# A change to a kernel

A Trainium2 kernel in raw Bass. Each change is traced through the code before it is run; then its result is given, and at the end why.

## The inputs

The reference program's inputs, by name, type and shape:

~~~text
x: float32 [32, 64, 512]
ctx_4096: float32 [32, 64, 512]
g_xattn: float32 [1]
g_ffn: float32 [1]
L0_xattn_Wq: float32 [4096, 512]
L0_xattn_Wk: float32 [1024, 512]
L0_xattn_Wv: float32 [1024, 512]
L0_xattn_Wd: float32 [512, 4096]
L0_ffn_qweight: int32 [512, 384]
L0_ffn_weight_scale: float32 [512, 1]
L0_ffn_weight_zero_point: float32 [512, 1]
L0_ffn_bias: float32 [512]
~~~

## The kernel

This version passes the check below. Parts that the changes do not touch are left out, as marked.

~~~python
from contextlib import ExitStack
import concourse.bass as bass
from concourse import mybir
F32 = mybir.dt.float32
F16 = mybir.dt.float16
BF16 = mybir.dt.bfloat16
I32 = mybir.dt.int32
ALU = mybir.AluOpType
ACT = mybir.ActivationFunctionType
AX = mybir.AxisListType
P = 128
B, S, D = 32, 64, 512
HEADS, GROUPS, DK = 32, 8, 128
HPG = HEADS // GROUPS
KC = D // P
TOKENS = B * S
BT = 512
BLOCKS = TOKENS // BT
TILES = BT // P
# ... lines 20 to 23 left out
HB = BT // 2
HK = D // 2
HI, LO = 0, 1
# ... lines 27 to 41 left out
NORMS = ((1, 0), (1, 1), (2, 0), (1, 2), (2, 1), (1, 3), (2, 2), (2, 3))
DVE_LO = (1, 3, 28, 29, 30, 31)
C0_DVE = (2, 3)
FFN_DVE = tuple(range(12, 16))
def build(nc, x, ctxT, wqT, wkT, wvT, wdT, g_x, g_f, qw, w_scale, w_zero, bias, out):
    with ExitStack() as stack:
# ... lines 48 to 51 left out
        def sem(name):
            return stack.enter_context(nc.semaphore(name))
# ... lines 54 to 57 left out
        kept_s = nc.dram_tensor("kept_s", [GROUPS, P, 2 * HPG * KC * DK], F16).ap()
# ... lines 59 to 61 left out
        raw_q = sb("raw_q", [P, 2, HPG, KC, DK])
        raw_kv = sb("raw_kv", [P, 4, KC, DK])
        raw_k = raw_kv[:, 0:2, :, :]
        raw_v = raw_kv[:, 2:4, :, :]
        raw_d = sb("raw_d", [P, 2, HPG, D])
# ... lines 67 to 69 left out
        wd = sb("wd", [P, 2, HPG, D], F16)
        q = sb("q", [P, 2, BPB, HALVES, HPG, HQ], F16)
# ... lines 72 to 74 left out
        sc = sb("sc", [P, HALVES, BPB, S])
        pr = sb("pr", [P, HALVES, BPB, 2, S], F16)
# ... lines 77 to 93 stand in the diff
        ff_rows = sb("ff_rows", [P, 3, D])
        ZERO_ROW, SCALE_ROW, BIAS_ROW = range(3)
        xn = sb("xn", [P, TILES, D])
        xh = sb("xh", [P, TILES, 2, D], F16)
        junk = sb("junk", [P, 2 * D], BF16)
# ... lines 99 to 104 stand in the diff
        ones = small[:, 0:1]
        odd = small[:, 1:3]
# ... lines 107 to 127 left out
        w_mul = sb("w_mul", [P, GROUPS + 1, 4])
# ... lines 129 to 136 left out
        py = [bank("py0"), bank("py1")]
# ... lines 138 to 145 left out
        def pair(name):
            return [sem(name + "0"), sem(name + "1")]
        wq_ld, wk_ld, wv_ld, wd_ld = pair("wq_ld"), pair("wk_ld"), pair("wv_ld"), pair("wd_ld")
# ... lines 149 to 155 stand in the diff
        r_mm, p1_ok, p5_ok, u2_ok = sem("r_mm"), sem("p1_ok"), sem("p5_ok"), sem("u2_ok")
        c11_ok, c12_ok, c22_ok = sem("c11_ok"), sem("c12_ok"), sem("c22_ok")
# ... lines 158 to 165 left out
        w_ss_ok, w_nm, w_exp_ok, w_mul_ok, w_pow_ok = [
            sem(s) for s in ("w_ss_ok", "w_nm", "w_exp_ok", "w_mul_ok", "w_pow_ok")]
# ... lines 168 to 171 left out
        wq_hi, wq_lo = sem("wq_hi"), sem("wq_lo")
        wk_hi, wk_lo = sem("wk_hi"), sem("wk_lo")
        wv_hi, wv_lo = sem("wv_hi"), sem("wv_lo")
        wd_hi, wd_lo = sem("wd_hi"), sem("wd_lo")
# ... lines 176 to 182 left out
        q_mm, q_hi, q_lo = sem("q_mm"), sem("q_hi"), sem("q_lo")
# ... lines 184 to 192 left out
        ffw_int, ffw_sum, ffw_ok, odd_ok = sem("ffw_int"), sem("ffw_sum"), sem("ffw_ok"), sem("odd_ok")
# ... lines 194 to 197 left out
        def wait(eng, s, count):
            if count > 0:
                eng.wait_ge(s, count)
# ... lines 201 to 212 left out
        def squares_done(s):
            return 4 + 6 * s if s < GROUPS else 4 + 6 * (GROUPS - 1) + 2
# ... lines 215 to 225 left out
        def wait_x_lo(eng, t):
            if t in DVE_LO:
                eng.wait_ge(xd_lo, DVE_LO.index(t) + 1)
# ... lines 229 to 234 left out
        FINAL = len(NORMS) - 1
        BY_PE = (0, 1, FINAL)
        def tile_count(t):
            return BY_PE.index(t // TILES) * TILES + t % TILES
        def transposed(eng, call):
            if call in BY_PE:
                eng.wait_ge(xT_ok, tile_count(TILES * (call + 1) - 1) + 1)
# ... lines 242 to 247 stand in the diff
        def pair_count(m, r):
            return 2 * (m - FIRST_FAST) + r + 1
        def run_count(m, r, i):
            return len(RUN) * (m - FIRST_FAST) + RUN.index((r, i)) + 1
        def deferred(n):
            return fast(n + 2)
        def half(bank):
            return bank[:, 0:HB]
        BANK_X, BANK_Y, BANK_Z = (pa[0], av[1]), (pa[1], pa[1]), (av[0], av[0])
        def quadrant(c, r, head, tokens):
# ... lines 258 to 274 stand in the diff
            eng.wait_ge(t12_ld, 16 * 16 * blocks)
            eng.wait_ge(t3_ld, 16 * 8 * blocks)
            eng.wait_ge(t4_ld, 16 * 8 * blocks)
        def ffn_of(n):
            g, tb = n % GROUPS, n // GROUPS
            if g == 3 and 0 < tb < BLOCKS - 1:
# ... lines 281 to 286 left out
        def _(sp):
            def load_qkv(g):
                par = g % 2
                if g >= 2:
                    sp.wait_ge(wq_hi, 4 * (g - 1))
                    sp.wait_ge(wq_lo, 4 * (g - 1))
                sp.dma_start(raw_q[:, par, :, :, :],
                             wqT[g].rearrange("p (h k n) -> p h k n", h=HPG, k=KC)).then_inc(wq_ld[par], 16)
                if g >= 2:
                    sp.wait_ge(wk_hi, g - 1)
                    sp.wait_ge(wk_lo, g - 1)
                sp.dma_start(raw_k[:, par, :, :], wkT[g].rearrange("p (k n) -> p k n", k=KC)).then_inc(wk_ld[par], 16)
                if g >= 2:
                    sp.wait_ge(wv_hi, g - 1)
                    sp.wait_ge(wv_lo, g - 1)
# ... lines 302 to 339 left out
            def back_d_last():
                sp.wait_ge(q_mm, 4 * (STEPS - 1))
# ... lines 342 to 349 left out
            def load_block(tb):
                wait(sp, stored, 16 * TILES * (tb - 2))
# ... lines 352 to 357 left out
            def transpose_norm(call, some):
                which, tb = NORMS[call]
                if which == 1:
                    wait(sp, q_mm, 4 * GROUPS * (tb - 1))
                    wait(sp, f_mm, TILES * (tb - 1))
                else:
                    sp.wait_ge(q_mm, 4 * GROUPS * (tb + 1))
                for t, c, i in some:
                    sp.wait_ge(x_hi, TILES * call + t + 1)
                    wait_x_lo(sp, TILES * call + t)
# ... lines 368 to 380 stand in the diff
                g, tb = n % GROUPS, n // GROUPS
                few = 4 if fast(n + 1) else 8
                if tb > 0 and g in (1, 2):
                    call = NORMS.index((2, tb - 1))
                    transpose_norm(call, transposes(call)[16 * (g - 1):16 * (g - 1) + few])
                if 0 < tb < BLOCKS - 1:
# ... lines 387 to 394 stand in the diff
                if tb > 0 and g in (1, 2):
                    call = NORMS.index((2, tb - 1))
# ... lines 397 to 427 stand in the diff
                        sp.dma_start(ff_raw[j::4, i, :], qw[word, rows, :]).then_inc(ff_ld, 16)
# ... lines 429 to 431 left out
            def store(t):
                if t in FFN_DVE:
                    sp.wait_ge(out_dve, FFN_DVE.index(t) + 1)
# ... lines 435 to 439 left out
            for half in range(2):
                sp.dma_start(raw_q[:, 0, 2 * half:2 * half + 2, :, :].rearrange("p h k n -> p (h k n)"),
                             wqT[0][:, half * 2 * D:(half + 1) * 2 * D]).then_inc(wq0_ld[half], 16)
# ... lines 443 to 453 left out
            for n in range(STEPS):
# ... lines 455 to 463 left out
                if g == 1 and tb + 1 < BLOCKS:
# ... lines 465 to 467 left out
                if tb == 0:
                    keep_d(g)
                    if g + 2 < GROUPS:
# ... lines 471 to 477 stand in the diff
                    back_d(n)
                transpose_rest(n)
                if m < STEPS:
                    duplicate_v(m)
# ... lines 482 to 493 stand in the diff
        @block.gpsimd
        def _(pool):
# ... lines 496 to 513 left out
            def weight_lo(out, raw, hi, scale, done):
                nonlocal scaled
                scaled += 1
                pool.tensor_scalar(raw, raw, scale, None, ALU.mult).then_inc(w_scaled, 1)
                pool.wait_ge(w_scaled, scaled)
                pool.tensor_tensor(out, raw, hi, ALU.subtract).then_inc(done, 1)
            def split_wd(g, h):
                pool.wait_ge(wd_hi, 4 * g + h + 1)
                weight_lo(wd[:, LO, h, :], raw_d[:, g % 2, h, :], wd[:, HI, h, :], w_mul[:, g + 1, 3:4], wd_lo)
            def split_wk(g):
                pool.wait_ge(wk_hi, g + 1)
                pool.wait_ge(wk_lo, g)
                weight_lo(wk[:, g % 2, LO, :, :], raw_k[:, g % 2, :, :], wk[:, g % 2, HI, :, :], w_mul[:, g, 1:2], wk_lo)
            def split_wv(g):
                pool.wait_ge(wv_hi, g + 1)
                pool.wait_ge(wv_lo, g)
# ... lines 530 to 534 left out
            def ln_rstd(call):
# ... lines 536 to 542 left out
                for i in range(3):
                    y = rs[:, i, :]
                    chained(pool.tensor_tensor(rs_t[:, :], y, y, ALU.mult))
                    chained(pool.tensor_tensor(rs_t[:, :], rs_t[:, :], half_var[:, :], ALU.mult))
                    chained(pool.tensor_scalar(rs_t[:, :], rs_t[:, :], 1.5, 1.0 if i < 2 else XN_SCALE,
# ... lines 548 to 555 stand in the diff
                pool.tensor_tensor(a21, a11, a21, ALU.subtract).then_inc(s_mix, 1)
                pool.wait_ge(s_mix, 4 * g + 2)
                pool.tensor_tensor(a11, a22, a11, ALU.subtract).then_inc(s_mix, 1)
# ... lines 559 to 565 stand in the diff
                wait_x_lo(pool, TILES * (call + 1) - 1)
                b11, b21 = xn[:, 0:2, 0:HK], xn[:, 0:2, HK:D]
                b12, b22 = xn[:, 2:4, 0:HK], xn[:, 2:4, HK:D]
                pool.tensor_tensor(b12, b12, b11, ALU.subtract).then_inc(t_mix, 1)
                pool.wait_ge(t_mix, done + 1)
                pool.tensor_tensor(b22, b22, b12, ALU.subtract).then_inc(t_mix, 1)
                pool.wait_ge(t_mix, done + 2)
# ... lines 573 to 579 stand in the diff
                    pool.wait_ge(row_ok, 3)
                pool.wait_ge(xn_ok, TILES * NORMS.index((2, t // TILES)) + t % TILES + 1)
                pool.tensor_tensor(acc(t), acc(t), ff_rows[:, BIAS_ROW, :], ALU.add).then_inc(xb_ok, 1)
            def ffn_add(t):
# ... lines 584 to 586 left out
                pool.tensor_tensor(acc(t), acc(t), part, ALU.add).then_inc(out_pool, 1)
            pool.wait_ge(const_ok, 1 + HPG)
# ... lines 589 to 591 left out
            for n in range(STEPS):
                g, tb = n % GROUPS, n // GROUPS
                call = norm_of(n)
# ... lines 595 to 602 stand in the diff
                        mixed_lo(mix_of(n), t)
                if call is not None:
                    ln_rstd(call)
                if ffn_of(n) is not None and fast(n + 1):
# ... lines 607 to 632 left out
        def _(act):
# ... lines 634 to 715 left out
            def ln_hi(t, summed):
# ... lines 717 to 723 left out
                at = NORMS[call][1] * TILES + t % TILES
                act.activation(xh[:, t % TILES, HI, :], xn[:, t % TILES, :], ACT.Copy,
                               accum_out=x_sum[:, at:at + 1] if summed else None).then_inc(x_hi, 1)
            def ln_out(t):
                act.wait_ge(xT_mm, tile_count(t) + 1)
                par = NORMS[t // TILES][1] % 2
                at = t % TILES * P
# ... lines 731 to 738 left out
            def p_transposed(n, p):
                act.wait_ge(pT_mm, 2 * n + p + 1)
                act.copy(pT[:, :, :, p * HQ:(p + 1) * HQ],
                         pp[:, :].bitcast(F16).rearrange("p (b h s) -> p b h s", b=BPB, h=HPG)).then_inc(pT_ok, 1)
            def av_part(n, j):
                act.wait_ge(av_mm, 4 * n + j + 1)
                for bb in range(2):
                    at = (2 * j + bb) * S
# ... lines 747 to 750 left out
            def copy_p1(m, r):
                act.wait_ge(r_mm, run_count(m, r, 1))
                wait(act, quad_lo, 3 * (pair_count(m, r) - 3) + 1)
                act.copy(p1[:, r, :], half(BANK_X[r])).then_inc(p1_ok, 1)
            def copy_p5(m, r):
                act.wait_ge(r_mm, run_count(m, r, 5))
                wait(act, quad_lo, 3 * (pair_count(m, r) - 2) + 2)
                act.copy(p5, half(BANK_Y[r])).then_inc(p5_ok, 1)
            def copy_u2(m, r):
                act.wait_ge(r_mm, run_count(m, r, 6))
                wait(act, quad_lo, 3 * (pair_count(m, r) - 1))
# ... lines 762 to 765 left out
            def hi_11(m, r):
                quad_hi(c11_ok, pair_count(m, r), r, 0, 0, p1[:, r, :]).then_inc(quad_hi_ok, 1)
            def hi_22(m, r):
                quad_hi(c22_ok, pair_count(m, r), r, 1, 1, p5).then_inc(quad_hi_ok, 1)
            def hi_12(m, r):
# ... lines 771 to 798 stand in the diff
            squares_q(0, 0)
# ... lines 800 to 819 left out
            for n in range(STEPS):
# ... lines 821 to 831 left out
                if fast(m):
# ... lines 833 to 843 left out
                    p_part(n, 1)
# ... lines 845 to 852 stand in the diff
                    hi_21(m, 1)
# ... lines 854 to 858 left out
                    if g in (5, 6) and tb + 1 < BLOCKS:
# ... lines 860 to 900 left out
                av_part(n, 0)
# ... lines 902 to 909 stand in the diff
                    squares_d(2, 0)
                    squares_d(2, 1)
                if g in (5, 6) and tb + 1 < BLOCKS:
                    split_ctx(tb + 1, (0, 1) if g == 5 else (2, 3))
                av_part(n, 2)
                if prep:
                    for h in range(HPG):
# ... lines 917 to 942 left out
        def _(dve):
# ... lines 944 to 959 left out
            def weight_scale(s, cols):
                powers_of_two(pp[:, cols], w_exp[:, cols], w_pow[:, s, cols], w_mul[:, s, cols],
                              w_nm, w_exp_ok, w_mul_ok, w_pow_ok, scale_count(s, cols.start))
# ... lines 963 to 975 left out
            def block_factors(tb):
# ... lines 977 to 983 left out
                at = slice(tb * GROUPS, (tb + 1) * GROUPS)
# ... lines 985 to 989 left out
            def lo_part(out, in0, scale, hi, done):
                dve.scalar_tensor_tensor(out=out, in0=in0, scalar=scale, in1=hi,
                                         op0=ALU.mult, op1=ALU.subtract).then_inc(done, 1)
# ... lines 993 to 1010 left out
            def add_11(m, r):
                dve.wait_ge(r_mm, run_count(m, r, 2))
                dve.wait_ge(p1_ok, pair_count(m, r))
                dve.tensor_tensor(p1[:, r, :], half(BANK_Z[r]), p1[:, r, :], ALU.add).then_inc(c11_ok, 1)
            def add_22(m, r):
                dve.wait_ge(r_mm, run_count(m, r, 7))
                dve.wait_ge(p5_ok, pair_count(m, r))
                dve.tensor_tensor(p5, half(BANK_X[r]), p5, ALU.add).then_inc(c22_ok, 1)
            def add_12(m, r):
                dve.wait_ge(r_mm, run_count(m, r, 3))
                dve.wait_ge(u2_ok, pair_count(m, r))
                dve.tensor_tensor(u2, half(BANK_Y[r]), u2, ALU.add).then_inc(c12_ok, 1)
            def quad_low(m, r, at, head, tokens, part):
                dve.wait_ge(quad_hi_ok, 3 * pair_count(m, r) - 3 + at)
# ... lines 1025 to 1033 left out
                quad_low(m, r, 3, 0, 1, u2)
            def lo_21(m, r):
# ... lines 1036 to 1046 stand in the diff
            def v_part(m):
                dve.wait_ge(v_hi, m + 1)
                lo_part(v_nat[:, :, LO, :], pa[1][:, :].rearrange("p (t n) -> p t n", t=TILES), K_SCALE,
                        v_nat[:, :, HI, :], v_lo)
            def scores(n, p):
                dve.wait_ge(s_mm, 2 * n + p + 1)
                dve.scalar_tensor_tensor(out=sc[:, p, :, 0:keys(p)], in0=(pp, ps)[p][:, 0:BPB * keys(p)].rearrange("p (b s) -> p b s", b=BPB),
                                         scalar=f_score[:, n:n + 1], in1=mask[:, :, S - keys(p):S].to_broadcast([P, BPB, keys(p)]),
                                         op0=ALU.mult, op1=ALU.add).then_inc(s_masked, 1)
# ... lines 1056 to 1061 left out
            def normalise(n, p):
                dve.wait_ge(exp_ok, 2 * n + p + 1)
                dve.tensor_reduce(row_sum[:, p, :], sc[:, p, :, 0:keys(p)], AX.X, ALU.add).then_inc(sum_ok, 1)
# ... lines 1065 to 1067 left out
                dve.scalar_tensor_tensor(out=sc[:, p, :, 0:keys(p)], in0=sc[:, p, :, 0:keys(p)], scalar=P_SCALE,
                                         in1=row_inv[:, p, :].unsqueeze(2).to_broadcast([P, BPB, keys(p)]),
                                         op0=ALU.mult, op1=ALU.mult).then_inc(norm_ok, 1)
# ... lines 1071 to 1074 left out
            def av_part(n, j):
                dve.wait_ge(av_hi, 4 * n + j + 1)
                for bb in range(2):
                    at = (2 * j + bb) * S
                    last = dve.scalar_tensor_tensor(
# ... lines 1080 to 1110 left out
            def ln_stats_of(call, pair):
                before = 4 * call + 2 * pair
                two = slice(pair, pair + 2)
# ... lines 1114 to 1118 left out
                dve.tensor_scalar(half_var[:, two], mv[:, two, 1], LN_EPS, -0.5, ALU.add, ALU.mult).then_inc(seed_ok, 1)
# ... lines 1120 to 1123 left out
                dve.tensor_scalar(rs[:, 0, two].bitcast(I32), rs_bits[:, two], -1.0, float(RSQRT_MAGIC),
                                  ALU.mult, ALU.add).then_inc(seed_ok, 1)
                dve.wait_ge(seed_ok, before + 4)
            def rstd_here(before, at):
# ... lines 1128 to 1133 left out
                for i in range(3):
# ... lines 1135 to 1137 left out
                    if i < 2:
                        chained(dve.scalar_tensor_tensor(out=rs[:, i + 1, at], in0=rs_u[:, at], scalar=1.5, in1=y,
                                                         op0=ALU.add, op1=ALU.mult))
                chained(dve.tensor_scalar(rs_u[:, at], rs_u[:, at], 1.5, XN_SCALE, ALU.add, ALU.mult))
                chained(dve.tensor_tensor(rstd[:, at], rs_u[:, at], rs[:, 2, at], ALU.mult))
            def ln_norm(t):
                call, at = t // TILES, t % TILES
                which, tb = NORMS[call]
                if 0 < call < len(NORMS) - 1:
# ... lines 1147 to 1154 stand in the diff
                dve.wait_ge(x_hi, t + 1)
                dve.wait_ge(xn_ok, t + 1)
                dve.tensor_tensor(xh[:, t % TILES, LO, :], xn[:, t % TILES, :], xh[:, t % TILES, HI, :],
                                  ALU.subtract).then_inc(xd_lo, 1)
            def second_rows():
                dve.tensor_reduce(odd[:, 0:1], ident[:, :].rearrange("p (i j) -> p j i", j=4)[:, 1, :], AX.X,
                                  ALU.add).then_inc(odd_ok, 1)
                dve.wait_ge(odd_ok, 1)
                dve.tensor_scalar(odd[:, 1:2], odd[:, 0:1], -1.0, None, ALU.mult).then_inc(odd_ok, 1)
                dve.wait_ge(odd_ok, 2)
# ... lines 1165 to 1182 stand in the diff
                dve.tensor_scalar(ff_rows[:, BIAS_ROW, :], ff_rows[:, BIAS_ROW, :], tg[:, 1:2], None,
                                  ALU.mult).then_inc(row_ok, 1)
                dve.wait_ge(row_ok, 1)
                dve.scalar_tensor_tensor(out=ff_rows[:, ZERO_ROW, :], in0=ff_rows[:, ZERO_ROW, :], scalar=-1.0,
                                         in1=ff_rows[:, SCALE_ROW, :], op0=ALU.mult, op1=ALU.mult).then_inc(row_ok, 1)
                dve.wait_ge(row_ok, 3)
            def ffn_zero(t):
                dve.wait_ge(xb_ok, t + 1)
                dve.wait_ge(x_hi, TILES * NORMS.index((2, t // TILES)) + t % TILES + 1)
                dve.scalar_tensor_tensor(out=acc(t), in0=ff_rows[:, ZERO_ROW, :], scalar=x_sum[:, t:t + 1],
                                         in1=acc(t), op0=ALU.mult, op1=ALU.add).then_inc(xr_ok, 1)
# ... lines 1194 to 1205 stand in the diff
            def ffn_result(t):
                dve.wait_ge(xr_ok, t + 1)
                dve.wait_ge(f_scaled, t + 1)
                dve.tensor_tensor(acc(t), acc(t), xn[:, t % TILES, :], ALU.add).then_inc(out_dve, 1)
# ... lines 1210 to 1238 left out
            dve.tensor_scalar(tgy[:, :], tg[:, 0:1], Y_UNSCALE, None, ALU.mult).then_inc(tgy_ok, 1)
            dve.wait_ge(tgy_ok, 1)
# ... lines 1241 to 1252 stand in the diff
                call = norm_of(n)
                ffn = ffn_of(n)
                prep = tb == 0 and g + 2 < GROUPS
                t0 = ffn * TILES if ffn is not None else 0
# ... lines 1257 to 1266 left out
                if fast(m):
# ... lines 1268 to 1287 left out
                    lo_12(m, 1)
# ... lines 1289 to 1299 stand in the diff
                    if ffn is not None:
                        ffn_scaled(t0 + 1)
                        ffn_scaled(t0 + 2)
                    if call is not None and g == 0:
# ... lines 1304 to 1339 left out
                for j in range(TILES):
# ... lines 1341 to 1362 left out
                    if g == norm_step(tb) - 1 and tb + 1 < BLOCKS:
                        if j < 2:
                            ln_bn(NORMS.index((1, tb + 1)), 2 + j)
                        elif j == 2:
                            ln_stats(NORMS.index((1, tb + 1)))
                    if n == GROUPS and j == 0:
# ... lines 1369 to 1376 stand in the diff
            scores(n, 0)
# ... lines 1378 to 1421 left out
        def _(pe):
# ... lines 1423 to 1431 left out
            def q_unit(m, h):
                g, tb = m % GROUPS, m // GROUPS
                if tb == 0:
                    pe.wait_ge(wq_hi, 4 * g + h + 1)
                    pe.wait_ge(wq_lo, 4 * g + h + 1)
                elif h == 0:
                    pe.wait_ge(q_back[m % 2], backs(m))
                if h == 0:
                    if g == 0:
                        transposed(pe, NORMS.index((1, tb)))
                    wait(pe, k_hi, m)
                    wait(pe, k_lo, m)
                elif h == 1:
                    wait(pe, v_hi, m)
                    wait(pe, v_lo, m)
# ... lines 1447 to 1449 left out
                product(pa[h % 2][:, :], lambda a, i: wq[:, m % 2, a, h, i, :], lambda b, i: xT[:, tb % 2, b, i, :],
                        KC).then_inc(q_mm, 1)
            def run(m, r, i):
                tb = m // GROUPS
# ... lines 1454 to 1464 stand in the diff
                    pe.wait_ge(k_lo, m)
                elif (r, i) == (0, 5):
                    pe.wait_ge(v_hi, m)
                    pe.wait_ge(v_lo, m)
                elif (r, i) == (0, 2):
# ... lines 1470 to 1480 left out
                elif i == 7:
                    pe.wait_ge(u2_ok, pair_count(m, r))
                elif i == 3:
                    pe.wait_ge(p5_ok, pair_count(m, r))
                elif i == 4:
# ... lines 1486 to 1496 stand in the diff
                w_half = 0 if i in (1, 6, 7) else 2
                b = xT[:, par, :, :, :] if i in (1, 2, 3) else tT[par]
                b_half = 0 if i in (1, 5, 7) else 2
                at = slice(HB, BT) if i in (3, 5, 6) else slice(0, HB)
# ... lines 1501 to 1507 left out
                if i == 4:
                    last.then_inc(q_mm, 2)
                else:
                    last.then_inc(r_mm, 1)
            def k_unit(m):
                g, tb = m % GROUPS, m // GROUPS
                if tb == 0:
                    pe.wait_ge(wk_hi, g + 1)
                    pe.wait_ge(wk_lo, g + 1)
                else:
                    pe.wait_ge(k_back[m % 2], backs(m))
                pe.wait_ge(q_hi, 4 * m + (2 if fast(m) else 3))
                pe.wait_ge(q_lo, 4 * m + (2 if fast(m) else 3))
# ... lines 1521 to 1529 left out
            def v_unit(m, tiles):
                g, tb = m % GROUPS, m // GROUPS
                if 0 in tiles:
                    if tb == 0:
                        pe.wait_ge(wv_hi, g + 1)
                        pe.wait_ge(wv_lo, g + 1)
                    else:
                        pe.wait_ge(v_back[m % 2], backs(m))
                    if fast(m):
                        pe.wait_ge(c12_ok, pair_count(m, 1))
                    else:
                        pe.wait_ge(q_hi, 4 * m + 4)
                        pe.wait_ge(q_lo, 4 * m + 4)
                for t in tiles:
                    at = slice(t * P, (t + 1) * P)
                    last = product(pa[1][:, at], lambda a, i: cT[:, tb % 2, a, i, at],
                                   lambda b, i: wv[:, m % 2, b, i, :], KC)
                if TILES - 1 in tiles:
                    last.then_inc(v_mm, 1)
# ... lines 1549 to 1617 left out
            def ln_transpose(t, av_before):
# ... lines 1619 to 1624 left out
                for c in (HI, LO):
                    for i in range(KC):
                        part = xh[:, t % TILES, c, i * P:(i + 1) * P]
                        at = (c * KC + i) * P
# ... lines 1629 to 1663 left out
            def weight_norms(first, last, ready, c_before=0):
# ... lines 1665 to 1667 left out
                done = pe.matmul(pp[:, first:last + 1], ones[:, :].to_broadcast([P, P]), w_ss[:, first:last + 1],
                                 start=True, stop=not halves)
                if halves:
                    at = slice(halves[0], halves[-1] + 1, 3)
                    more = slice(4 + halves[0] // 3, 5 + halves[-1] // 3)
                    done = pe.matmul(pp[:, at], ones[:, :].to_broadcast([P, P]), w_ss[:, more],
                                     start=False, stop=True)
                done.then_inc(w_nm, 1)
# ... lines 1676 to 1693 left out
            k_unit(0)
# ... lines 1695 to 1703 stand in the diff
                ffn = ffn_of(n)
                t0 = ffn * TILES if ffn is not None else 0
                score_unit(n, 0)
                score_unit(n, 1)
                if fast(m):
# ... lines 1709 to 1847 left out
~~~

## The check

Each version is built for the chip and then run in the instruction-level simulator with its race detector on. The run must end, and the outputs must be finite and agree with the reference within bounds. A version can fail by a data race, a semaphore race, a deadlock, NaN or inf, wrong values, a read of memory that it has not written, or a refusal by the build. The simulator fills memory that was never written with NaN and refuses most reads of bytes that still belong to an earlier tile. The race detector takes semaphore waits and drains, with what follows from them, as order. Queue order serves between TensorE's matmuls and transposes, except in the row-tile case below; on another engine it does not order a compute instruction's write after an earlier compute instruction's read, whatever the distance. It also counts as data races, when nothing orders them, two engines on one PSUM bank and 32-partition quadrant, reads included; two matmuls from different row tiles of one tiling mode into one bank and quadrant; and two Pool instructions in which different Q7 cores both read or both write the same 16 partitions, the cores being counted from each operand's start partition. A wait on an engine's compute instruction covers its earlier compute instructions. Most reads of SBUF or PSUM bytes last written under another tensor's name are refused, padding included.

## Change 1, to the kernel above

~~~diff
--- before.py
+++ after.py
@@ -77,17 +77,15 @@
         pT = sb("pT", [P, BPB, HPG, S], F16)
         att = sb("att", [P, 2, HPG, BT], F16)
         c_raw = sb("c_raw", [P, KC, BT])
-        ff_raw = raw_q[:, 0, :, :, :].rearrange("p h k n -> p h (k n)").bitcast(I32)
-        ff_int = raw_d[:, 0, :, :].bitcast(I32)
-        ff_sum = raw_d[:, 1, :, :]
         tT = [raw[:, 0, :, :, :].rearrange("p h k n -> p (h k n)").bitcast(F16).rearrange(
             "p (c k n) -> p c k n", c=2, k=KC) for raw in (raw_q, raw_d.rearrange("p c h (k n) -> p c h k n", k=KC))]
         ws = [raw[:, 1, :, :, :].rearrange("p h k n -> p (h k n)").bitcast(F16).rearrange(
             "p (c h k n) -> p c h k n", c=2, h=HPG, k=KC)
             for raw in (raw_q, raw_d.rearrange("p c h (k n) -> p c h k n", k=KC))]
-        raw_s = raw_d[:, 0, :, :]
+        raw_s = [raw_d[:, 0, :, :], raw_q[:, 0, :, :, :].rearrange("p h k n -> p h (k n)")]
         th = raw_kv.rearrange("p a k n -> p (a k n)").bitcast(F16).rearrange("p (t c n) -> p t c n", t=TILES, c=2)
         xs = raw_kv.rearrange("p t k n -> p t (k n)")
+        ff_raw = raw_kv.rearrange("p t k n -> p t (k n)").bitcast(I32)
         wd_last = raw_q[:, 1, :, :, :].rearrange("p h k n -> p (h k n)").bitcast(F16).rearrange(
             "p (c h n) -> p c h n", c=2, h=HPG)
         ff_w = sb("ff_w", [P, KC, D], F16)
@@ -99,6 +97,8 @@
         u2 = junk[:, 0:D].bitcast(F32)
         p5 = junk[:, D:2 * D].bitcast(F32)
         p1 = sb("p1", [P, 2, HB])
+        ff_int = p1[:, :, :].rearrange("p r n -> p (r n)").bitcast(I32)
+        ff_sum = junk[:, :].bitcast(F32)
         ident = sb("ident", [P, P], F16)
         mask = sb("mask", [P, 1, S])
         small = sb("small", [P, 70])
@@ -149,7 +149,7 @@
         q_kept, k_kept, v_kept, d_kept = sem("q_kept"), sem("k_kept"), sem("v_kept"), sem("d_kept")
         q_back, k_back, v_back, d_back = pair("q_back"), pair("k_back"), pair("v_back"), sem("d_back")
         d_last = sem("d_last")
-        s_ld, s_kept, s_back = sem("s_ld"), sem("s_kept"), pair("s_back")
+        s_ld, s_kept, s_back = pair("s_ld"), pair("s_kept"), pair("s_back")
         s_mix, s_hi, s_lo = sem("s_mix"), sem("s_hi"), sem("s_lo")
         t_mix, t_hi, t_lo = sem("t_mix"), sem("t_hi"), sem("t_lo")
         t12_ld, t3_ld, t4_ld = sem("t12_ld"), sem("t3_ld"), sem("t4_ld")
@@ -242,6 +242,7 @@
             else:
                 eng.wait_ge(xT_ld, 16 * sum(len(transposes(c)) for c in range(2, call + 1)))
         FIRST_FAST = 2 * GROUPS
+        FIRST_BLOCK = FIRST_FAST // GROUPS
         RUN = ((0, 1), (0, 5), (0, 2), (0, 6), (0, 7), (0, 3), (1, 1), (1, 5), (1, 2), (1, 6), (1, 7), (1, 3))
         def fast(m):
             return FIRST_FAST <= m < STEPS
@@ -258,17 +259,17 @@
             return q[:, c, tokens * BPB // 2:(tokens + 1) * BPB // 2, :, 2 * r + head, :]
         def by_batch(part):
             return part.rearrange("p (b u s) -> p b u s", b=BPB // 2, u=HALVES)
+        def stage_uses(g):
+            return [e for e in range(g) if STAGE[e] == STAGE[g]]
         def mixing(n):
-            if n in (FIRST_FAST - 3, FIRST_FAST - 2):
-                return n - (FIRST_FAST - 3)
-            g = n - (FIRST_FAST - 2)
-            return g if 2 <= g < GROUPS else None
+            return {8: (0, 1), 9: (2, 3), 10: (4, 5), 12: (6,), 13: (7,)}.get(n, ())
+        STAGE = (0, 1, 0, 1, 0, 1, 0, 0)
         def mix_of(n):
             g, tb = n % GROUPS, n // GROUPS
-            return tb + 1 if g == 4 and 0 < tb < BLOCKS - 1 else None
+            return tb + 1 if g == 4 and FIRST_BLOCK <= tb + 1 < BLOCKS else None
         def transposes(call):
             return [(t, c, i) for t in range(TILES) for c in (HI, LO) for i in range(KC)
-                    if NORMS[call][0] == 2 or t < 2 or i >= 2]
+                    if NORMS[call][0] == 2 or NORMS[call][1] < FIRST_BLOCK or t < 2 or i >= 2]
         MIXED = ([(t, c, i) for t in (2, 3) for c in (HI, LO) for i in range(KC)]
                  + [(t, c, i) for i_half in ((0, 1), (2, 3)) for t in (0, 1) for c in (HI, LO) for i in i_half])
         def mixed_done(eng, blocks):
@@ -368,13 +369,10 @@
                     sp.dma_start(xT[:, tb % 2, c, i, t * P:(t + 1) * P], xh[:, t, c, i * P:(i + 1) * P],
                                  transpose=True).then_inc(xT_ld, 16)
             def transpose_mixed(tb, some):
-                if tb == 2:
-                    sp.wait_ge(ffw_ok, KC)
-                else:
-                    sp.wait_ge(s_lo, HPG * GROUPS)
+                sp.wait_ge(s_lo, HPG * GROUPS)
                 for t, c, i in some:
-                    sp.wait_ge(t_hi, TILES * (tb - 2) + t + 1)
-                    sp.wait_ge(t_lo, TILES * (tb - 2) + t + 1)
+                    sp.wait_ge(t_hi, TILES * (tb - FIRST_BLOCK) + t + 1)
+                    sp.wait_ge(t_lo, TILES * (tb - FIRST_BLOCK) + t + 1)
                     sp.dma_start(tT[tb % 2][:, c, i, t * P:(t + 1) * P], th[:, t, c, i * P:(i + 1) * P],
                                  transpose=True).then_inc(t12_ld if t >= 2 else t3_ld if i < 2 else t4_ld, 16)
             def transpose_first(n):
@@ -387,8 +385,8 @@
                     call = NORMS.index((1, tb + 1))
                     if g in (4, 5):
                         transpose_norm(call, transposes(call)[16 * (g - 4):16 * (g - 4) + few])
-                    elif g == 6 and tb == 1:
-                        transpose_mixed(tb + 1, MIXED[12:20])
+                    elif g == 6 and tb + 1 >= FIRST_BLOCK:
+                        transpose_mixed(tb + 1, MIXED[12:16 if fast(n + 1) else 20])
             def transpose_rest(n):
                 g, tb = n % GROUPS, n // GROUPS
                 few = 4 if fast(n + 1) else 8
@@ -397,31 +395,32 @@
                     transpose_norm(call, transposes(call)[16 * (g - 1) + few:16 * g])
                 if 0 < tb < BLOCKS - 1:
                     call = NORMS.index((1, tb + 1))
-                    if g == 4:
-                        transpose_norm(call, transposes(call)[few:16])
-                    elif g == 5:
-                        transpose_norm(call, transposes(call)[16 + few:24])
-                        if tb == 1:
-                            transpose_mixed(tb + 1, MIXED[0:12])
-                    elif g == 6:
-                        transpose_mixed(tb + 1, MIXED[20:32] if tb == 1 else MIXED[12:32])
+                    if g in (4, 5):
+                        transpose_norm(call, transposes(call)[16 * (g - 4) + few:16 * (g - 3)])
+                    if g == 5 and tb + 1 >= FIRST_BLOCK:
+                        transpose_mixed(tb + 1, MIXED[0:12])
+                    elif g == 6 and tb + 1 >= FIRST_BLOCK:
+                        transpose_mixed(tb + 1, MIXED[16 if fast(n + 1) else 20:32])
             def load_mix(g):
-                if g == 0:
-                    sp.wait_ge(ffw_ok, KC)
+                if stage_uses(g):
+                    sp.wait_ge(s_lo, HPG * (stage_uses(g)[-1] + 1))
                 else:
-                    sp.wait_ge(s_lo, HPG * g)
-                sp.dma_start(raw_s, wqT[g].rearrange("p (h n) -> p h n", h=HPG)).then_inc(s_ld, 16)
+                    sp.wait_ge(wq_lo, HPG * GROUPS)
+                    sp.wait_ge(wq_hi, HPG * GROUPS)
+                    sp.wait_ge(wd_lo, HPG * GROUPS)
+                    sp.wait_ge(wd_hi, HPG * GROUPS)
+                sp.dma_start(raw_s[STAGE[g]], wqT[g].rearrange("p (h n) -> p h n", h=HPG)).then_inc(s_ld[STAGE[g]], 16)
             def keep_mix(g):
                 sp.wait_ge(s_hi, HPG * (g + 1))
                 sp.wait_ge(s_lo, HPG * (g + 1))
-                sp.dma_start(kept_s[g], ws[g % 2].rearrange("p c h k n -> p (c h k n)")).then_inc(s_kept, 16)
+                sp.dma_start(kept_s[g], ws[g % 2].rearrange("p c h k n -> p (c h k n)")).then_inc(s_kept[g % 2], 16)
             def back_mix(m):
                 sp.wait_ge(q_mm, 4 * (m - 1))
-                sp.wait_ge(s_kept, 16 * GROUPS)
+                sp.wait_ge(s_kept[m % 2], 16 * GROUPS // 2)
                 sp.dma_start(ws[m % 2].rearrange("p c h k n -> p (c h k n)"), kept_s[m % GROUPS]).then_inc(s_back[m % 2], 16)
             def load_ffn():
-                sp.wait_ge(wq_lo, 4 * GROUPS)
-                sp.wait_ge(wq_hi, 4 * GROUPS)
+                sp.wait_ge(wk_lo, GROUPS)
+                sp.wait_ge(wv_lo, GROUPS)
                 for i in range(KC):
                     rows = slice(i * P // 4, (i + 1) * P // 4)
                     for j, word in enumerate((0, 0, 1, 2)):
@@ -471,7 +470,7 @@
                         load_d(g + 2)
                 if GROUPS <= m + 1 < STEPS:
                     back_qkv(m + 1)
-                if m + 1 >= FIRST_FAST + GROUPS and fast(m + 1):
+                if fast(m + 1):
                     back_mix(m + 1)
                 transpose_first(n)
                 if fast(m) and n < LAST:
@@ -482,12 +481,10 @@
                 if ffn_of(n) is not None:
                     for t in range(ffn_of(n) * TILES, (ffn_of(n) + 1) * TILES):
                         store(t)
-                if mixing(n) is not None:
-                    keep_mix(mixing(n))
-                if mixing(n + 1) is not None:
-                    load_mix(mixing(n + 1))
-                if g == 5 and tb == 2:
-                    transpose_mixed(tb + 1, MIXED[0:12])
+                for done in mixing(n):
+                    keep_mix(done)
+                for done in mixing(n + 1):
+                    load_mix(done)
             for t in LATE[:2] + FFN_DVE[:2] + LATE[2:] + FFN_DVE[2:]:
                 store(t)
             sp.wait_ge(stored, 16 * BLOCKS * TILES)
@@ -548,8 +545,8 @@
                                                ALU.add, ALU.mult))
                     chained(pool.tensor_tensor(rs[:, i + 1, :] if i < 2 else rstd[:, :], rs_t[:, :], y, ALU.mult))
             def mix_weights(g):
-                pool.wait_ge(s_ld, 16 * (g + 1))
-                two = raw_s.rearrange("p (r e) n -> p r e n", e=2)
+                pool.wait_ge(s_ld[STAGE[g]], 16 * (len(stage_uses(g)) + 1))
+                two = raw_s[STAGE[g]].rearrange("p (r e) n -> p r e n", e=2)
                 a11, a12 = two[:, :, 0, 0:HK], two[:, :, 0, HK:D]
                 a21, a22 = two[:, :, 1, 0:HK], two[:, :, 1, HK:D]
                 pool.tensor_tensor(a22, a22, a21, ALU.add).then_inc(s_mix, 1)
@@ -559,7 +556,7 @@
                 pool.wait_ge(s_mix, 4 * g + 3)
                 pool.tensor_tensor(a12, a12, a11, ALU.subtract).then_inc(s_mix, 1)
             def mix_norm(tb):
-                call, done = NORMS.index((1, tb)), 4 * (tb - 2)
+                call, done = NORMS.index((1, tb)), 4 * (tb - FIRST_BLOCK)
                 if fast(GROUPS * (tb - 1) + 5):
                     pool.wait_ge(q_lo, 4 * (GROUPS * (tb - 1) + 5) + 2)
                 pool.wait_ge(x_hi, TILES * (call + 1))
@@ -573,7 +570,7 @@
                 pool.tensor_tensor(b21, b21, b22, ALU.subtract).then_inc(t_mix, 1)
                 pool.tensor_tensor(b11, b22, b11, ALU.subtract).then_inc(t_mix, 1)
             def mixed_lo(tb, t):
-                pool.wait_ge(t_hi, TILES * (tb - 2) + t + 1)
+                pool.wait_ge(t_hi, TILES * (tb - FIRST_BLOCK) + t + 1)
                 pool.tensor_tensor(th[:, t, LO, :], xn[:, t, :], th[:, t, HI, :], ALU.subtract).then_inc(t_lo, 1)
             def residual(t):
                 if t == 0:
@@ -595,8 +592,8 @@
                 if n == 0:
                     split_wk(1)
                     split_wv(1)
-                if mixing(n) is not None:
-                    mix_weights(mixing(n))
+                for some in mixing(n):
+                    mix_weights(some)
                 if mix_of(n) is not None:
                     mix_norm(mix_of(n))
                     for t in range(TILES):
@@ -771,28 +768,22 @@
                 quad_hi(c12_ok, pair_count(m, r), r, 0, 1, u2).then_inc(quad_hi_ok, 1)
             def hi_21(m, r):
                 quad_hi(q_mm, 4 * m + 2 * r + 2, r, 1, 0, half(BANK_X[r])).then_inc(q_hi, 2)
-            def mix_hi(g, heads):
-                if 0 in heads:
-                    act.wait_ge(s_mix, 4 * (g + 1))
-                    if g == 0:
-                        act.wait_ge(wq_lo, HPG * GROUPS)
-                    elif g == 1:
-                        act.wait_ge(ffw_ok, KC)
-                    else:
-                        act.wait_ge(q_mm, 4 * (FIRST_FAST + g - 1))
-                        act.wait_ge(s_kept, 16 * (g - 1))
-                for h in heads:
-                    act.activation(ws[g % 2][:, HI, h, :, :], raw_s[:, h, :].rearrange("p (k n) -> p k n", k=KC),
+            def mix_hi(g):
+                act.wait_ge(s_mix, 4 * (g + 1))
+                if g < 2:
+                    act.wait_ge(wq_lo, HPG * GROUPS)
+                    act.wait_ge(wd_lo, HPG * GROUPS)
+                else:
+                    act.wait_ge(s_kept[g % 2], 16 * (g // 2))
+                for h in range(HPG):
+                    act.activation(ws[g % 2][:, HI, h, :, :], raw_s[STAGE[g]][:, h, :].rearrange("p (k n) -> p k n", k=KC),
                                    ACT.Copy, scale=w_mul[:, g, 0:1]).then_inc(s_hi, 1)
             def mixed_hi(tb, t):
                 if t == 0:
-                    act.wait_ge(t_mix, 4 * (tb - 1))
+                    act.wait_ge(t_mix, 4 * (tb - FIRST_BLOCK + 1))
                     act.wait_ge(out_pool, TILES * (tb - 1))
-                    if tb == 2:
-                        act.wait_ge(wk_lo, GROUPS)
-                        act.wait_ge(wv_lo, GROUPS)
-                    else:
-                        mixed_done(act, 1)
+                    if tb > FIRST_BLOCK:
+                        mixed_done(act, tb - FIRST_BLOCK)
                 act.activation(th[:, t, HI, :], xn[:, t, :], ACT.Copy).then_inc(t_hi, 1)
             act.wait_ge(const_0, 1)
             act.activation(primed[:, :], ones[:, :], ACT.Exp)
@@ -845,8 +836,6 @@
                     copy_p5(m, 1)
                     copy_u2(m, 1)
                     hi_11(m, 1)
-                    if mixing(n) is not None:
-                        mix_hi(mixing(n), range(HPG))
                     hi_22(m, 1)
                     hi_12(m, 1)
                     p_transposed(n, 0)
@@ -902,8 +891,8 @@
                 av_part(n, 1)
                 if ahead:
                     v_part(m)
-                if mixing(n) is not None:
-                    mix_hi(mixing(n), range(HPG))
+                for some in mixing(n):
+                    mix_hi(some)
                 if prep:
                     squares_kv(g + 2)
                 if n == 0:
@@ -1036,11 +1025,10 @@
                 dve.wait_ge(q_hi, 4 * m + 2 * r + 2)
                 dve.scalar_tensor_tensor(out=quadrant(LO, r, 1, 0), in0=by_batch(half(BANK_X[r])), scalar=Q_SCALE,
                                          in1=quadrant(HI, r, 1, 0), op0=ALU.mult, op1=ALU.subtract).then_inc(q_lo, 2)
-            def mix_lo(g, heads):
-                for h in heads:
-                    dve.wait_ge(s_hi, HPG * g + h + 1)
-                    lo_part(ws[g % 2][:, LO, h, :, :], raw_s[:, h, :].rearrange("p (k n) -> p k n", k=KC),
-                            w_mul[:, g, 0:1], ws[g % 2][:, HI, h, :, :], s_lo)
+            def mix_lo(g, h):
+                dve.wait_ge(s_hi, HPG * g + h + 1)
+                lo_part(ws[g % 2][:, LO, h, :, :], raw_s[STAGE[g]][:, h, :].rearrange("p (k n) -> p k n", k=KC),
+                        w_mul[:, g, 0:1], ws[g % 2][:, HI, h, :, :], s_lo)
             def k_part(m):
                 dve.wait_ge(k_hi, m + 1)
                 lo_part(k[:, LO, :], pa[0][:, :], K_SCALE, k[:, HI, :], k_lo)
@@ -1147,8 +1135,8 @@
                     dve.wait_ge(rs_ok, 12 * call)
                 if call > 0:
                     wait_x_lo(dve, t - TILES)
-                if call > 2 and NORMS[call - 1][0] == 1:
-                    dve.wait_ge(t_lo, TILES * (NORMS[call - 1][1] - 2) + at + 1)
+                if call > 0 and NORMS[call - 1][0] == 1 and NORMS[call - 1][1] >= FIRST_BLOCK:
+                    dve.wait_ge(t_lo, TILES * (NORMS[call - 1][1] - FIRST_BLOCK) + at + 1)
                 dve.tensor_scalar(xn[:, at, :], acc(tb * TILES + at), mv[:, at, 0:1],
                                   rstd[:, at:at + 1], ALU.subtract, ALU.mult).then_inc(xn_ok, 1)
             def ln_lo(t):
@@ -1165,18 +1153,18 @@
             def ffn_weight(i):
                 if i == 0:
                     dve.wait_ge(ff_ld, 16 * (4 * KC + 3))
-                    dve.wait_ge(wd_hi, 4 * GROUPS)
-                    dve.wait_ge(wd_lo, 4 * GROUPS)
-                dve.tensor_scalar(ff_int[:, i, :], ff_raw[:, i, :], 0, 63,
+                    dve.wait_ge(w_ss_ok, squares_done(GROUPS))
+                wait(dve, ffw_ok, i)
+                dve.tensor_scalar(ff_int, ff_raw[:, i, :], 0, 63,
                                   ALU.logical_shift_right, ALU.bitwise_and).then_inc(ffw_int, 1)
                 dve.tensor_scalar(ff_raw[:, i, :], ff_raw[:, i, :], 6, 63,
                                   ALU.logical_shift_right, ALU.bitwise_and).then_inc(ffw_int, 1)
                 dve.wait_ge(ffw_int, 2 * i + 2)
-                dve.scalar_tensor_tensor(out=ff_sum[:, i, :], in0=ff_raw[:, i, :], scalar=odd[:, 0:1],
-                                         in1=ff_int[:, i, :], op0=ALU.mult, op1=ALU.add).then_inc(ffw_sum, 1)
+                dve.scalar_tensor_tensor(out=ff_sum, in0=ff_raw[:, i, :], scalar=odd[:, 0:1],
+                                         in1=ff_int, op0=ALU.mult, op1=ALU.add).then_inc(ffw_sum, 1)
                 dve.wait_ge(ffw_sum, i + 1)
-                dve.scalar_tensor_tensor(out=ff_w[:, i, :], in0=ff_int[:, i, :], scalar=odd[:, 1:2],
-                                         in1=ff_sum[:, i, :], op0=ALU.mult, op1=ALU.add).then_inc(ffw_ok, 1)
+                dve.scalar_tensor_tensor(out=ff_w[:, i, :], in0=ff_int, scalar=odd[:, 1:2],
+                                         in1=ff_sum, op0=ALU.mult, op1=ALU.add).then_inc(ffw_ok, 1)
             def ffn_rows():
                 dve.tensor_scalar(ff_rows[:, SCALE_ROW, :], ff_rows[:, SCALE_ROW, :], tg[:, 1:2], 1.0 / XN_SCALE,
                                   ALU.mult, ALU.mult).then_inc(row_ok, 1)
@@ -1194,12 +1182,10 @@
             def ffn_scaled(t):
                 wait_x_lo(dve, TILES * NORMS.index((2, t // TILES)) + t % TILES)
                 dve.wait_ge(f_mm, t + 1)
-                if t == 0:
-                    dve.wait_ge(wk_lo, GROUPS)
-                    dve.wait_ge(wv_lo, GROUPS)
-                elif t % TILES == 0 and t not in FFN_DVE:
+                if t % TILES == 0 and t > 0 and t not in FFN_DVE:
                     dve.wait_ge(out_pool, t)
-                    mixed_done(dve, t // TILES)
+                    if t // TILES + 2 > FIRST_BLOCK:
+                        mixed_done(dve, t // TILES + 2 - FIRST_BLOCK)
                 bank, part = pa if t in LATE else py, xn if t in FFN_DVE else xs
                 dve.tensor_tensor(part[:, t % TILES, :], bank[t % 2][:, :], ff_rows[:, SCALE_ROW, :],
                                   ALU.mult).then_inc(f_scaled, 1)
@@ -1241,12 +1227,12 @@
             ctx_factors(0)
             k_part(0)
             weight_scale(1, slice(0, 1))
+            weight_scale(1, slice(1, 3))
             dve.wait_ge(w_mul_ok, 3)
             for h in range(2):
                 high(wq[:, 1, HI, h, :, :], raw_q[:, 1, h, :, :], w_mul[:, 1, 0:1], wq_hi)
                 split_wq(1, h)
             v_part(0)
-            weight_scale(1, slice(1, 3))
             dve.wait_ge(const_ok, 1 + HPG)
             for n in range(LAST):
                 g, tb, m = n % GROUPS, n // GROUPS, n + 1
@@ -1289,11 +1275,7 @@
                     lo_21(m, 1)
                     if ffn is not None:
                         ffn_scaled(t0)
-                    if mixing(n) is not None:
-                        mix_lo(mixing(n), (0, 1))
                     k_part(m)
-                    if mixing(n) is not None:
-                        mix_lo(mixing(n), (2, 3))
                     if g == 1 and tb == BLOCKS - 1:
                         for t in LATE:
                             ffn_zero(t)
@@ -1369,8 +1351,9 @@
                         second_rows()
                     if n in (GROUPS + 1, GROUPS + 2) and j % 2 == 1:
                         ffn_weight(2 * (n - GROUPS - 1) + j // 2)
-                    if mixing(n) is not None and not fast(m):
-                        mix_lo(mixing(n), (j,))
+                    for some in mixing(n):
+                        for h in ((0, 1), (2, 3), (), ())[j] if some % 2 == 0 else ((), (0,), (1, 2), (3,))[j]:
+                            mix_lo(some, h)
                 if n == GROUPS:
                     ffn_rows()
             n, last = LAST, len(NORMS) - 1
@@ -1454,11 +1437,7 @@
                 par = tb % 2
                 if (r, i) == (0, 1):
                     pe.wait_ge(q_back[m % 2], backs(m))
-                    if m < FIRST_FAST + GROUPS:
-                        pe.wait_ge(s_hi, HPG * (m - FIRST_FAST + 1))
-                        pe.wait_ge(s_lo, HPG * (m - FIRST_FAST + 1))
-                    else:
-                        pe.wait_ge(s_back[m % 2], 16 * ((m - FIRST_FAST - GROUPS) // 2 + 1))
+                    pe.wait_ge(s_back[m % 2], 16 * ((m - FIRST_FAST) // 2 + 1))
                     if m % GROUPS == 0:
                         transposed(pe, NORMS.index((1, tb)))
                     pe.wait_ge(k_hi, m)
@@ -1486,11 +1465,11 @@
                     pe.wait_ge(c22_ok, pair_count(m, r))
                 if m % GROUPS == 0 and r == 0:
                     if i == 5:
-                        pe.wait_ge(t12_ld, 16 * 16 * (tb - 1))
+                        pe.wait_ge(t12_ld, 16 * 16 * (tb - FIRST_BLOCK + 1))
                     elif i == 7:
-                        pe.wait_ge(t3_ld, 16 * 8 * (tb - 1))
+                        pe.wait_ge(t3_ld, 16 * 8 * (tb - FIRST_BLOCK + 1))
                     elif i == 4:
-                        pe.wait_ge(t4_ld, 16 * 8 * (tb - 1))
+                        pe.wait_ge(t4_ld, 16 * 8 * (tb - FIRST_BLOCK + 1))
                 bank = (BANK_X if i in (1, 6, 7, 4) else BANK_Y if i in (5, 3) else BANK_Z)[r]
                 a = wq[:, m % 2, :, :, :, :] if i in (1, 2, 4) else ws[m % 2]
                 head = 2 * r + (1 if i in (4, 5, 7) else 0)
@@ -1695,9 +1674,9 @@
             v_unit(0, range(TILES // 2))
             pe.wait_ge(w_exp_ok, 2)
             weight_norms(0, 0, 6)
-            v_unit(0, range(TILES // 2, TILES))
             pe.wait_ge(w_exp_ok, 3)
             weight_norms(1, 2, squares_done(1) - 2)
+            v_unit(0, range(TILES // 2, TILES))
             for n in range(LAST):
                 g, tb, m = n % GROUPS, n // GROUPS, n + 1
                 call = norm_of(n)
~~~

### Trace

1. Hunks in order.
- `ff_raw` moves from `raw_q[:,0]` to `raw_kv`. `raw_s` becomes two stages, `raw_d[:,0]` and `raw_q[:,0]`.
- `ff_int` aliases `p1` and `ff_sum` aliases `junk`, one row each.
- `s_ld` and `s_kept` become pairs.
- `FIRST_BLOCK` = 16 // 8 = 2.
- New `stage_uses`, `STAGE`; `mixing` returns tuples for n = 8, 9, 10, 12, 13; `mix_of` and `transposes` use `FIRST_BLOCK`.
- `transpose_mixed` always waits `s_lo` ≥ 32; the transpose slices are regrouped.
- `load_mix`, `back_mix` and `load_ffn` get new waits; `back_mix` runs for every fast step.
- Pool `mix_weights`, ACT `mix_hi` and DVE `mix_lo` work per stage and leave the fast path.
- `mixed_hi` and `ffn_scaled` lose their `wk_lo`/`wv_lo` waits.
- `ffn_weight` waits `w_ss_ok` and `ffw_ok`.
- `weight_scale(1, slice(1, 3))` moves earlier on DVE, `v_unit(0, 2..3)` later on PE.
- PE `run` always waits `s_back`.

2. Index rewrites. With `FIRST_BLOCK` = 2, `tb - FIRST_BLOCK` equals `tb - 2`. `mix_of` gives tb+1 in {2,3}, as before. In `transposes`, `NORMS[call][1] < 2` adds only calls 0 and 1, both in `BY_PE`. For calls (1,2) and (1,3) the list has 24 entries, so `[16+few:32]` clips at 24. `mixed_done(dve, t//TILES + 2 - 2)` and `mixed_done(act, 1)` keep their values. In `ln_norm` the new condition holds for calls 4 and 6, as before. For tb=2, g=6, `MIXED[12:16]` plus `[16:32]` and `[0:12]` at g=5 cover all 32 entries.

3. Shapes. `ff_raw` is [P,4,512] I32, 8 KiB of `raw_kv`. `p1` holds 2×256 fp32 = 512 words. `junk` holds 1024 bf16 = 512 fp32. Both match `ff_raw[:, i, :]`, and no buffer is added. `ff_int` and `ff_sum` are written by DVE before their first read.

4. Stage loads. `stage_uses`: g0 [], g1 [], g2 [0], g3 [1], g4 [0,2], g5 [1,3], g6 [0,2,4], g7 [0,2,4,6]. SP order at step ends:
- n=7: load 0, 1.
- n=8: keep 0, 1, load 2, 3.
- n=9: keep 2, 3, load 4, 5.
- n=10: keep 4, 5.
- n=11: load 6.
- n=12: keep 6, load 7.
- n=13: keep 7.

Pool waits on `s_ld[0]` for 16, 32, 48, 64, 80 and on `s_ld[1]` for 16, 32, 48. Could two loads fill one count? `load_mix(g)` waits `s_lo` ≥ 4·(previous use+1), which follows the previous load through `s_mix` and `s_hi`. One load per semaphore is in flight, and that same wait orders the overwrite after ACT, DVE and Pool reads.

5. First loads and `ws`. `load_mix(0)` and `(1)` wait `wq_lo`, `wq_hi`, `wd_lo`, `wd_hi` ≥ 32, so the raw weights have been consumed. `mix_hi` for g<2 waits `wq_lo` and `wd_lo`; ACT's own reads of the raw slots lie under the hi waits that reach it through `s_ld` and `s_mix`. The old overlap of `ws[1]` with `ff_sum` is gone.

6. `s_kept`. `mix_hi(g)` waits `s_kept[g%2]` ≥ 16·(g//2): g2 16, g4 32, g6 48; g3 16, g5 32, g7 48. Keep g needs `s_hi` of g, which follows that wait, so increments come one DMA at a time. `16 * GROUPS // 2` = 64, reached by keeps 0, 2, 4, 6 and by 1, 3, 5, 7. `back_mix(16)` is issued at n=14, after keep 6 (n=12); `back_mix(17)` at n=15, after keep 7 (n=13). PE waits `s_back[m%2]` ≥ 16 for m=16, 17 and 128 for m=30, 31, matching eight returns per parity. `q_mm` ≥ 4(m−1) frees the slot. Line 341 shows `back_d_last` with its `q_mm` wait unchanged for `wd_last`.

7. Pool order of two groups. `mix_weights(1)` starts directly after the fourth op of g=0, with only the `s_ld` wait between. Can `s_mix` ≥ 4g+2 = 6 be met wrongly? One engine increments it in order, and the check states that a wait on an engine's compute instruction covers its earlier compute instructions. The operands all start at partition 0 and lie in different stages, so no Q7 core crosses into another's partitions.

8. DVE `s_lo` order at n=8: j0 g0 h0,1; j1 g0 h2,3 then g1 h0; j2 g1 h1,2; j3 g1 h3. The counts run 1 to 8 in group order. Cycle test: ACT issues `mix_hi(0)` and `mix_hi(1)` after `av_part(n,1)`, before `av_part(n,2)`. They need Pool's step 8 and SP's loads from the end of n=7. DVE at j0 needs `s_hi` 1; ACT's `av_part(n,1)` needs `av_mm` 4n+2, and the old code already had `mix_lo(.,(0,))` at j0 with the same dependency. `mix_hi(2)` at n=9 needs keep 0 and load 2 from SP's end of step 8, which need only DVE step 8. SP now blocks at n=8 to 10 until the same DVE step ends. The PE waits on later SP work are partly left out; no printed line forms a cycle. `transpose_mixed(2)` at n=13 waits `s_lo` ≥ 32 in `transpose_rest`, before keep 7, and DVE produces that count in step 13 from load 7 at the end of n=12. `MIXED[0:12]` for tb=2 now sits before `duplicate_v(m)`; it needs `t_lo` from Pool step 20, which needs `q_lo` for m=21, all earlier work.

9. `load_ffn` into `raw_kv`. It waits `wk_lo` and `wv_lo` ≥ 8. Pool's lo ops wait on `wk_hi`/`wv_hi`, so ACT's hi reads are covered. The call site is left out.

10. `ffn_weight` with single rows. Trip i writes `ff_int` after `ffw_ok` ≥ i, which covers the previous trip's reads of both rows. `ff_sum` is read after `ffw_sum`. The first `junk` write is ordered after the squares by `w_ss_ok` ≥ 48. `ln_hi` writes a printed destination other than `junk`. The later ACT writes `copy_p1(16,0)` and `copy_p5` follow `r_mm`, hence `s_back`, `s_kept` ≥ 64 and `s_lo` ≥ 28, issued on DVE at n=12, after `ffn_weight(3)` at n=10.

11. `th` and `xs` overwrite `ff_raw`. ACT `mixed_hi(2,0)` no longer waits `wk_lo`, and no `ffw_ok` wait is printed. It waits `t_mix` ≥ 4. `mix_norm(2)` waits `x_hi` and `wait_x_lo` of call 3, which follow `xn_ok` from DVE `ln_norm` of call 3. `ln_bn` for (1,2) runs at `norm_step(1) - 1`, and the transposes of that call sit at g=4, 5, so its norm falls near n=11 to 12, after n=10. That wait covers `ffn_weight`. It also waits `out_pool` ≥ 4, which follows `ffn_scaled` at n=11. DVE `ffn_scaled(0)` writes `xs` on the same engine that read `ff_raw`: queue order does not serve. It waits `f_mm` ≥ 1, and that matmul reads `ff_w`, so PE must have waited on `ffw_ok`; that line is left out. DVE's own `ffw_sum` ≥ 4 wait in trip 3 directly covers the last read of `ff_raw`, which closes it.

12. Prologue reorder. PE: `v_unit(0, 0..1)`, norms(0,0), `w_exp_ok` ≥ 3, norms(1,2), then `v_unit(0, 2..3)`. DVE: both `weight_scale` calls, then `v_part(0)`. The second scale needs `w_nm` from norms(1,2), which needs ACT squares; if ACT waited on `v_mm` first, PE reaches `v_unit` only after those squares. ACT's prologue order and `powers_of_two` are left out, so this stays open. The `pp` write is guarded by `w_exp_ok` ≥ 3 against the previous read.

13. Weighing. No printed line leads to a certain fault; counts, slots and aliases agree. The riskiest new access is ACT's write of `th` over `ff_raw`, closed by `out_pool` ≥ 4 and `t_mix`, with `ffw_sum` closing the `xs` write. Residual risk lies in the unseen prologue and in unseen writers of `junk`. The forecast is a pass.

Verdict before the run: it passes the check (chance of passing: 66 in 100).

### Result

The version passed the check.

## Why change 1 passed

A near version failed with a data race:

~~~text
RaceCondition: Single-core race (core 0)
WRITE(p1) without proper synchronization with prior op READ(p1) which is DVE instruction #515, but this WRITE is only synchronized with DVE instructions through #514.
Prior Instruction I-5240 : DVE TensorScalarPtr wait:S[ffw_sum]>=1 out=[dt.float16@ff_w_set:[[2048, 128], [1, 512]]] in=[dt.int32@p1_set:[[512, 128], [1, 512]], dt.float32@small_set+2:[[70, 128], [1, 1]], dt.float32@junk_set:[[512, 128], [1, 512]]] op0=AluOpType.mult reverse0=False op1=AluOpType.add reverse1=False apply_transpose=False is_tensor_scalar_addr=False is_scalar_tensor_tensor=True is_tensor_tensor_scan=False negate_second_output=False  update:S[ffw_ok]++1
[cut]
~~~

From that version to this one:

~~~diff
--- before.py
+++ after.py
@@ -150,5 +150,5 @@
         q_back, k_back, v_back, d_back = pair("q_back"), pair("k_back"), pair("v_back"), sem("d_back")
         d_last = sem("d_last")
-        s_ld, s_kept, s_back = pair("s_ld"), sem("s_kept"), pair("s_back")
+        s_ld, s_kept, s_back = pair("s_ld"), pair("s_kept"), pair("s_back")
         s_mix, s_hi, s_lo = sem("s_mix"), sem("s_hi"), sem("s_lo")
         t_mix, t_hi, t_lo = sem("t_mix"), sem("t_hi"), sem("t_lo")
@@ -414,8 +414,8 @@
                 sp.wait_ge(s_hi, HPG * (g + 1))
                 sp.wait_ge(s_lo, HPG * (g + 1))
-                sp.dma_start(kept_s[g], ws[g % 2].rearrange("p c h k n -> p (c h k n)")).then_inc(s_kept, 16)
+                sp.dma_start(kept_s[g], ws[g % 2].rearrange("p c h k n -> p (c h k n)")).then_inc(s_kept[g % 2], 16)
             def back_mix(m):
                 sp.wait_ge(q_mm, 4 * (m - 1))
-                sp.wait_ge(s_kept, 16 * GROUPS)
+                sp.wait_ge(s_kept[m % 2], 16 * GROUPS // 2)
                 sp.dma_start(ws[m % 2].rearrange("p c h k n -> p (c h k n)"), kept_s[m % GROUPS]).then_inc(s_back[m % 2], 16)
             def load_ffn():
@@ -775,5 +775,5 @@
                     act.wait_ge(wd_lo, HPG * GROUPS)
                 else:
-                    act.wait_ge(s_kept, 16 * (g - 1))
+                    act.wait_ge(s_kept[g % 2], 16 * (g // 2))
                 for h in range(HPG):
                     act.activation(ws[g % 2][:, HI, h, :, :], raw_s[STAGE[g]][:, h, :].rearrange("p (k n) -> p k n", k=KC),
@@ -1155,4 +1155,5 @@
                     dve.wait_ge(ff_ld, 16 * (4 * KC + 3))
                     dve.wait_ge(w_ss_ok, squares_done(GROUPS))
+                wait(dve, ffw_ok, i)
                 dve.tensor_scalar(ff_int, ff_raw[:, i, :], 0, 63,
                                   ALU.logical_shift_right, ALU.bitwise_and).then_inc(ffw_int, 1)
~~~

The most fragile place is `ffn_weight`. The change turned `ff_int` from four separate rows of `raw_d` into one row aliasing `p1` (2 × 256 fp32, 512 words), reused by all four trips. Trip i ends with the `scalar_tensor_tensor` into `ff_w[:, i, :]`, which reads `ff_int` and `ff_sum` and increments `ffw_ok`. Trip i+1 opens by writing `ff_int`. The rule comes from the check: outside TensorE, queue order does not order a compute instruction's write after an earlier compute instruction's read. `wait(dve, ffw_ok, i)` supplies the order, with counts 1, 2, 3 for trips 1 to 3. The original kernel needed no such wait because each trip used its own `ff_int[:, i, :]`.

The near version lacked that line. Its message names I-5240, with `wait:S[ffw_sum]>=1`, output `ff_w`, inputs `p1` and `junk`, update `ffw_ok`: the last instruction of trip 0, DVE #515. The write to `p1` was synchronized only through #514, likely the `ff_sum` instruction that `ffw_sum` ≥ 1 covers. The writer is cut from the message; it is likely the first `tensor_scalar` of trip 1. The Trainium skill, "VectorE: DVE Perf Modes", measures stale data for a same-engine read after a write, not for this order; the chip was not run.

The trace in hindsight. Step 10 decided it: `ffw_ok` ≥ i orders each rewrite of the single row, and the near version's race falls exactly there. Step 13 named `th` over `ff_raw` as riskiest instead. Step 10's chain quotes "`s_lo` ≥ 28" for `s_kept` ≥ 64: for m=16 the 64 comes from keeps 0, 2, 4, 6, and keep 6 waits 4·7 = 28, which holds. Steps 8, 9, 11 and 12 rested on left-out lines; step 11 guessed the position of call 3's norm. The pass settles, for the simulator, the open doubts on the prologue reorder, an SP cycle and unseen writers of `junk`.

To carry over. When a change collapses per-trip scratch rows into one reused row on VectorE, check that before the first write of each trip there is a wait on the last reader of the previous trip or on a later compute instruction of VectorE, or an explicit drain, since the check takes no order from the queue there.
